# A change to a kernel

A Trainium2 kernel in raw Bass. Each change is traced through the code before it is run; then its result is given, and at the end why.

## The kernel

This version passes the check below. Parts that the changes do not touch are left out, as marked.

~~~python
from contextlib import ExitStack
import concourse.bass as bass
from concourse import mybir
F32, I32, U32, BF16 = mybir.dt.float32, mybir.dt.int32, mybir.dt.uint32, mybir.dt.bfloat16
ALU, ACT, AX = mybir.AluOpType, mybir.ActivationFunctionType, mybir.AxisListType
P = 128
EPS = 1e-5
WIN = 128
GT = 4
GE = GT * P
EA_GROUPS = 4
EA_SLOTS = 3
M_SLOTS = 7
Q_SLOTS = 3
M2_SLOTS = 6
SEL_SLOTS = 3
SG = 3
SPAN = 32
EB = SG * P
HALF = GE // 2
NODE_SLOTS = 3
X_GROUPS = 20
X_FIRST = 8
LEAD = 3
HOT_SLOTS = 3
ROW_SLOTS = 4
SMALLEST = 1e-20
def ceil_div(a, b):
    return -(-a // b)
def build(nc, x, src_main, src_tail, dst_main, dst_tail, dst, ea_main, ea_tail, W1, b1, g1, be1, W2, b2, g2, be2, W3, b3, out):
    N, NF = x.shape
    EF, E = ea_tail.shape[0], dst.shape[0]
    L = W1.shape[1]
    D2 = W2.shape[0]
    assert NF == P and L == 2 * P and D2 == NF + L + 1
    KC = D2 // P
    GF = E // GE
    TAIL = E - GF * GE
    assert 0 < TAIL <= P and src_main.shape[1] == GF * GT and 2 * EF == P
    NG = GF + 1
    TCOLS = GF * GT + 1
    BN_ = 4 * P
    EW = max(TCOLS, 3 * BN_)
    NH = ceil_div(N, P)
    NPAD = max(N + WIN, NH * P, 12628)
    NB = ceil_div(N, BN_)
    XL = 2
    NXL = ceil_div(NB, XL)
    FULL_S = GF // SG
    NS = FULL_S + 1
    assert GF == SG * FULL_S + 1 and GT * SPAN == P
    GC = ceil_div(GT * NS, P)
    EAU = ceil_div(GF, EA_GROUPS)
    assert NH <= P and KC == 3 and NB >= 2
    XG_OVER = 4
    def block_nodes(b):
        return min(BN_, N - b * BN_)
    def tiles_of(b):
        return [(t, b * BN_ + t * P, min(P, N - b * BN_ - t * P)) for t in range(ceil_div(block_nodes(b), P))]
    def halves(b):
        return ceil_div(len(tiles_of(b)), 2)
    def groups_of(s):
        return range(s * SG, min(NG, (s + 1) * SG))
    def tiles_of_set(s):
        return sum(tiles(g) for g in groups_of(s))
    def tiles(g):
        return GT if g < GF else 1
    def rows(g):
        return P if g < GF else TAIL
    SET_NODES = N * SG * GE
    def first_set(b):
        return max(0, b * BN_ * E // SET_NODES - 2)
    def last_set(b):
        return min(NS, ceil_div((b + 1) * BN_ * E, SET_NODES) + 1) if b < NB - 1 else NS
    due = []
    for b in range(NB):
        due.append(max(last_set(b), due[-1] + 5) if due else last_set(b))
    LAST = due[-1] + 10
    PRODUCT_STEP = (8, 9, 11, 12, 14, 15, 17, 18, 20)
    ROW_SET = (4, 7, 7)
# ... lines 81 to 91 left out
    assert len(set(product_at) | set(init_at) | set(odd_at) | set(halves_at)) == (3 * KC + 1 + KC) * NB + len(halves_at)
    assert len(stats_at) == KC * NB and NB <= SPAN and all(init_set[s] == 0 or s < first_set(init_set[s]) + 2 for s in init_set)
    P1_d = nc.dram_tensor("P1_d", (N, L), F32, kind="Internal").ap()
    m_d = nc.dram_tensor("m_d", (NG, P, GT * L), F32, kind="Internal").ap()
    range_d = nc.dram_tensor("range_d", (2 * GC, P), F32, kind="Internal").ap()
    with ExitStack() as ctx:
        def sb(name, shape, dt=F32):
            return ctx.enter_context(nc.sbuf_tensor(name, shape, dt))
        def sem(name):
            return ctx.enter_context(nc.semaphore(name))
# ... lines 102 to 107 left out
        x_all = nodes[:, :].rearrange("p (t f) -> p t f", f=NF)
        hT = [nodes[:, BN_ * b:min(BN_ * b + BN_, NH * P)] for b in range(NB)]
        plane = [sums[:, 0, :], sums[:, 1, :], nodes[:, :]]
        def n1_rows(c, b):
            n, c0 = block_nodes(b), b * BN_
            if c:
                return plane[c][:, c0:c0 + n]
            return sums[:, 0, c0 - BN_:c0 - BN_ + n] if b else spare[:, 0:n]
        taken = [1024 * (M_SLOTS + Q_SLOTS + EA_SLOTS)]
        def early(cols, parts=P):
            a = taken[0]
            taken[0] += cols
            assert taken[0] <= 2 * NPAD
            return flat[0:parts, a:a + cols]
        m_s = [flat[:, 1024 * i:1024 * i + 1024] for i in range(M_SLOTS)]
        q_s = [flat[:, 1024 * (M_SLOTS + i):1024 * (M_SLOTS + i + 1)] for i in range(Q_SLOTS)]
        ea_s = [flat[:, 1024 * (M_SLOTS + Q_SLOTS + i):1024 * (M_SLOTS + Q_SLOTS + i + 1)] for i in range(EA_SLOTS)]
        assert M_SLOTS >= ROW_SLOTS + 2 and ROW_SLOTS * BN_ <= 2048
        p1_s = [m_s[i].rearrange("p (t f) -> p t f", t=4) for i in range(ROW_SLOTS)]
        h_row = [flat[:, 1024 * ROW_SLOTS + BN_ * i:1024 * ROW_SLOTS + BN_ * (i + 1)].rearrange("p (t f) -> p t f", t=4)
                 for i in range(ROW_SLOTS)]
        dst_f = sb("dst_f", [P, TCOLS])
        idx = late[:, 0:TCOLS].bitcast(I32)
# ... lines 131 to 149 left out
        at += P // 2
        assert at <= 1024 * M2_SLOTS + 6 * L and 3 * EW <= 1024 * M2_SLOTS
        late_end = at
        at = 1024 * M2_SLOTS
# ... lines 154 to 170 left out
        o_n = [late[:, BN_ * (3 + i):BN_ * (4 + i)].rearrange("p (t f) -> p t f", t=4) for i in range(NODE_SLOTS)]
        ident = sb("ident", [P, P])
        iota = sb("iota", [P, P])
        ones = sb("ones", [P, P])
# ... lines 175 to 194 left out
        free += [late[:, a:a + GE] for a in range(late_end, late.shape[1] - GE + 1, GE)]
        xg_n = min(len(free), X_GROUPS, GF // 12)
        xg = [free[j].rearrange("p (t f) -> p t f", f=NF) for j in range(xg_n)]
        xg_at = [X_FIRST + j * ((GF - X_FIRST - 2) // xg_n) for j in range(xg_n)]
# ... lines 199 to 207 left out
        win_row = early(3 * NS + 4 + 2 * NB, 1)
        assert max(taken[0], grp_end) <= scratch + (XG_OVER + 1) * GE
        CLEAR = xg_at[min(XG_OVER, xg_n - 1)] + 1
        LOAD, RANGE = CLEAR + 2, CLEAR + 5
        ring = []
        for g in range(NG):
            if g + 2 in xg_no:
                ring.append((True, xg_no[g + 2]))
            ring.append((False, g))
        ring_of = {entry: n for n, entry in enumerate(ring)}
        place_m = {g: ring_of[False, g] % LEAD for g in range(NG)}
        place_T = [ring_of[True, j] % LEAD for j in range(xg_n)]
        TURN = next(g for g in range(RANGE + 2, NG) if place_m[g + 1] == LEAD - 1
                    and not any(h in xg_no for h in range(g - 2, g + 6)))
        SEND, BACK = TURN + 2, TURN + 7
        assert BACK < GF
        rng = sb("rng", [P, 2 * GC])
        slot_no = sb("slot_no", [P, 1])
        off_n = sb("off_n", [P, NS])
        base_i = sb("base_i", [1, NS], I32)
        wide = sb("wide", [1, 1])
        wide_i = sb("wide_i", [1, 1], I32)
        a_col = sb("a_col", [P, 2])
        t_col = sb("t_col", [P, 2])
        pick = sb("pick", [P, 2])
        g1_col, be1_col = sb("g1_col", [P, 2]), sb("be1_col", [P, 2])
        bn_col = sb("bn_col", [P, 6, 2])
        MEAN, VAR, SD, RS, C, INV = range(6)
        cnt_s = sb("cnt_s", [NH, 2, P])
        bn2_st = sb("bn2_st", [P, KC, NB, 6])
        bn2_mv = sb("bn2_mv", [P, KC + 1, 2])
        bn2 = sb("bn2", [P, 4, KC + 1])
        fb_hi, fb_lo, fb_eq = sb("fb_hi", [P, GT]), sb("fb_lo", [P, GT]), sb("fb_eq", [P, GT])
        fb_w, fb_t = sb("fb_w", [P, 1]), sb("fb_t", [P, 1])
        psum = ctx.enter_context(nc.psum_tensor("psum", [P, 8, 512], F32))
        ps_m = [psum[:, i:i + 2, :].rearrange("p a b -> p (a b)") for i in (0, 2, 6)]
        ps_tot, ps_cnt = psum[:, 4, :], psum[:, 5, :]
        ps_fin = psum[:, 0, 0:4].rearrange("p (h v) -> p h v", h=2)
        ps_slot = [psum[:, i, 0:L] for i in range(2)]
        ps_seg = psum[:, 2, 0:2 * WIN]
        ps_bc = psum[:, 3, :]
        ps_odd, ps_bias = psum[:, 6, 0:P], psum[:, 6, 0:KC + 1]
        ps_n = [psum[:, 4 + i, :] for i in range(2)]
        ps_T = psum[:, 7, 0:L]
        s_const = sem("s_const")
        s_w1 = sem("s_w1")
        s_w = sem("s_w")
        s_wp = sem("s_wp")
        s_x = [sem(f"s_x{i}") for i in range(NXL)]
        s_ei = sem("s_ei")
        s_clear, s_grp = sem("s_clear"), sem("s_grp")
        s_idx, s_xg = sem("s_idx"), sem("s_xg")
        s_xmv, s_xsd, s_xr, s_xh, s_xT, s_xTs = (sem(n) for n in ("s_xmv", "s_xsd", "s_xr", "s_xh", "s_xT", "s_xTs"))
        s_ei0 = sem("s_ei0")
        s_v = sem("s_v")
        s_sgn = sem("s_sgn")
        s_lnmv = sem("s_lnmv")
        s_lnsd = sem("s_lnsd")
        s_lnr = sem("s_lnr")
        s_h = sem("s_h")
        s_hT = sem("s_hT")
        s_hTs = sem("s_hTs")
        s_p1m = sem("s_p1m")
        s_p1 = sem("s_p1")
        s_p1w = [sem(f"s_p1w{i}") for i in range(ROW_SLOTS)]
        s_rng, s_rngT, s_rngs, s_rngw, s_rngl = (sem(n) for n in ("s_rng", "s_rngT", "s_rngs", "s_rngw", "s_rngl"))
        s_flag = sem("s_flag")
        s_gat = [sem(f"s_gat{i}") for i in range(M_SLOTS)]
        s_ea = [sem(f"s_ea{i}") for i in range(EA_SLOTS)]
        s_eam = sem("s_eam")
# ... lines 278 to 330 left out
        def row_tiles_dma(eng, dram, sbuf, b, to_sbuf, done):
            n = block_nodes(b)
            full = n // P
            parts = []
            if full:
                parts.append((dram[b * BN_:b * BN_ + full * P, :].rearrange("(t p) f -> p t f", p=P), sbuf[:, 0:full, :]))
            if n % P:
                parts.append((dram[b * BN_ + full * P:b * BN_ + n, :], sbuf[0:n % P, full, :]))
            for d, s in parts:
                eng.dma_start(s if to_sbuf else d, d if to_sbuf else s).then_inc(done, 16)
            return len(parts)
        def row_parts(b):
            n = block_nodes(b)
            return (1 if n // P else 0) + (1 if n % P else 0)
        def windows_free(eng):
            for s in range(M_SLOTS):
                eng.wait_ge(s_mw[s], 16 * len(range(s, NG, M_SLOTS)))
            eng.wait_ge(s_st, NG)
            eng.wait_ge(s_eam, NG)
        def full_and_rest(b):
            tl = tiles_of(b)
            full = sum(1 for q in tl if q[2] == P)
            return ([(0, full, P)] if full else []) + [(q[0], 1, q[2]) for q in tl if q[2] < P]
        def slot_count(b, per, slots=2):
            return 16 * sum(per(i) for i in range(b % slots, b + 1, slots))
        def table_written(eng):
            for b in range(max(0, NB - ROW_SLOTS), NB):
                eng.wait_ge(s_p1w[b % ROW_SLOTS], slot_count(b, row_parts, ROW_SLOTS))
        x_parts = [sum(row_parts(b) for b in range(c * XL, min(NB, c * XL + XL))) for c in range(NXL)]
        W1_LOADS, W_LOADS, COLUMN_LOADS = 6, 6, 10
        @block.sync
        def _(sp):
            for c in range(NXL):
                for b in range(c * XL, min(NB, c * XL + XL)):
                    row_tiles_dma(sp, x, x_all[:, 4 * b:min(4 * b + 4, NH), :], b, True, s_x[c])
                if c == 0:
                    for d, s in [(b1_bc[:, :], b1.partition_broadcast(P)), (W1b_bc[:, :], W1[NF, :].partition_broadcast(P)),
# ... lines 368 to 375 left out
            def load_indices():
                sp.wait_ge(s_ei0, 2)
                sp.dma_start(idx[0:TAIL, TCOLS - 1:], src_tail).then_inc(s_ei, 16)
                sp.dma_start(dst_hi_i[:, 0:TCOLS - 1], dst_main).then_inc(s_ei, 16)
                sp.dma_start(dst_hi_i[0:TAIL, TCOLS - 1:], dst_tail).then_inc(s_ei, 16)
            def load_ranges():
                for c in range(GC):
                    n = min(P, GT * FULL_S - c * P)
                    if n > 0:
                        sp.dma_start(grp_i[0:n, c, :], dst[c * EB * P:(c * P + n) * EB].rearrange("(g e) -> g e", e=EB)).then_inc(s_grp, 16)
                for k in range(GT):
                    row = GT * FULL_S + k
                    end = E if k == GT - 1 else FULL_S * SG * GE + (k + 1) * P
                    sp.dma_start(grp_i[row % P:row % P + 1, row // P, :],
                                 dst[end - EB:end].rearrange("(g e) -> g e", g=1)).then_inc(s_grp, 16)
            def load_ea(u):
                if u >= EA_SLOTS:
                    sp.wait_ge(s_eam, EA_GROUPS * (u - EA_SLOTS + 1))
                a = u * EA_GROUPS * HALF
                n = min(EA_GROUPS * HALF, GF * HALF - a)
                sp.dma_start(ea_s[u % EA_SLOTS][:, 0:n], ea_main[:, a:a + n]).then_inc(s_ea[u % EA_SLOTS], 16)
            for b in range(NB):
                sp.wait_ge(s_p1, b + 1)
                row_tiles_dma(sp, P1_d, p1_s[b % ROW_SLOTS], b, False, s_p1w[b % ROW_SLOTS])
                if b == 0:
                    load_indices()
                    sp.dma_start(ea_t[:, :], ea_tail).then_inc(s_eat, 16)
                for u in range(min(EA_SLOTS, EAU)):
                    if b == min(XL + u, NB - 1):
                        load_ea(u)
            for g in range(NG):
                u = g // EA_GROUPS + 1
                if g % EA_GROUPS == EA_GROUPS - 1 and u + EA_SLOTS - 1 < EAU:
                    load_ea(u + EA_SLOTS - 1)
                sp.wait_ge(s_m, g + 1)
# ... lines 411 to 442 left out
            sp.wait_ge(s_n1s, KC * NB)
            for b in range(min(NODE_SLOTS, NB)):
                row_tiles_dma(sp, x, x_n[b], b, True, s_xn[b])
            for b in range(NB):
# ... lines 447 to 449 left out
                if b + NODE_SLOTS < NB:
                    row_tiles_dma(sp, x, x_n[i], b + NODE_SLOTS, True, s_xn[i])
            for b in range(max(0, NB - NODE_SLOTS), NB):
                sp.wait_ge(s_out[b % NODE_SLOTS], slot_count(b, row_parts, NODE_SLOTS))
        @block.gpsimd
        def _(pool):
            pool.memset(idx[:, TCOLS - 1:], 0).then_inc(s_ei0, 1)
            pool.memset(dst_hi_i[:, TCOLS - 1:], 0).then_inc(s_ei0, 1)
            pool.memset(ident[:, :], 0.0).then_inc(s_const, 1)
            pool.iota(iota[:, :], pattern=[[1, P]], base=0, channel_multiplier=0,
                      allow_small_or_imprecise_dtypes=True).then_inc(s_const, 1)
# ... lines 461 to 465 left out
            pool.wait_ge(s_const, 6)
            pool.affine_select(out=ident[:, :], in_=ident[:, :], compare_op=ALU.not_equal, fill=1.0, base=0,
                               pattern=[[-1, P]], channel_multiplier=1).then_inc(s_const, 1)
            pool.wait_ge(s_idx, 16)
# ... lines 470 to 500 left out
            def scale(b):
                n, c0 = block_nodes(b), b * BN_
                pool.wait_ge(s_scale, b + 1)
                v = sums[:, :, c0:c0 + n]
                pool.tensor_tensor(v, v, scale_bc[:, 0:n].unsqueeze(1).to_broadcast([P, 2, n]), ALU.mult).then_inc(s_n0, 1)
# ... lines 506 to 524 left out
                                       dst_f[:, s * SG * GT:s * SG * GT + n].unsqueeze(2).to_broadcast([P, n, SPAN]),
                                       iota[:, 0:SPAN].unsqueeze(1).to_broadcast([P, n, SPAN]), ALU.subtract).then_inc(s_diff, 1)
            with pool.Else():
                pool.wait_ge(s_B, 1)
                for b in range(NB):
                    scale(b)
        @block.scalar
        def _(act):
            act.dma_start(idx[:, 0:TCOLS - 1], src_main).then_inc(s_idx, 16)
            with nc.allow_non_contiguous_dma(reason="a few hundred parameters, once"):
                for v, c in ((g2, g2c), (be2, be2c), (b2, b2c), (W2[NF, :], W2bc)):
                    act.dma_start(c[:, 0:KC], v[0:KC * P].rearrange("(c p) -> p c", p=P)).then_inc(s_wp, 16)
                    act.dma_start(c[:, KC:], v[KC * P:].partition_broadcast(P)).then_inc(s_wp, 16)
                for v, c in ((g1, g1_col), (be1, be1_col)):
                    act.dma_start(c[:, :], v.rearrange("(h p) -> p h", p=P)).then_inc(s_wp, 16)
            act.wait_ge(s_const, 7)
            def chunk_tiles(c):
                return 4 * XL * c, min(4 * NB, 4 * XL * (c + 1))
            def ln_sqrt(c):
                a, z = chunk_tiles(c)
                act.wait_ge(s_lnmv, c + 1)
                act.activation(ln_r[:, a:z], ln_mv[:, a:z, 1], ACT.Sqrt, bias=eps[:, 0:1]).then_inc(s_lnsd, 1)
            def h_rows(b):
                if b >= ROW_SLOTS:
                    act.wait_ge(s_hT, b - ROW_SLOTS + 1)
                for t, a, r in tiles_of(b):
                    i = 4 * b + t
                    ins = act.activation(h_row[b % ROW_SLOTS][0:r, t, :], x_all[0:r, i, :], ACT.Relu,
                                         bias=ln_b[0:r, i:i + 1], scale=ln_r[0:r, i:i + 1])
                ins.then_inc(s_h, 1)
            def hT_copy(b):
                n = block_nodes(b)
                act.wait_ge(s_hT, b + 1)
                act.activation(hT[b][:, 0:n], psum[:, 6 + b % 2, 0:n], ACT.Copy).then_inc(s_hTs, 1)
            for c in range(min(2, NXL)):
                ln_sqrt(c)
            for b in range(NB):
                c = b // XL
                if b % XL == 0:
                    act.wait_ge(s_lnr, c + 1)
                h_rows(b)
                if b >= 1:
                    hT_copy(b - 1)
                if b % XL == XL - 1 and c + 2 < NXL:
                    ln_sqrt(c + 2)
            hT_copy(NB - 1)
            for g in range(NG):
                r, w = rows(g), tiles(g) * L
                act.wait_ge(s_m, g + 1)
                if g >= Q_SLOTS:
                    act.wait_ge(s_st, g - Q_SLOTS + 1)
                act.activation(q_s[g % Q_SLOTS][0:r, 0:w], m_s[g % M_SLOTS][0:r, 0:w], ACT.Square).then_inc(s_q, 1)
                if g + 8 in xg_no:
                    j = xg_no[g + 8]
                    act.wait_ge(s_xmv, j + 1)
                    act.activation(xg_r[:, 4 * j:4 * j + 4], xg_mv[:, 4 * j:4 * j + 4, 1], ACT.Sqrt,
                                   bias=eps[:, 0:1]).then_inc(s_xsd, 1)
                if g + 7 in xg_no:
                    j = xg_no[g + 7]
                    act.wait_ge(s_xr, j + 1)
                    for k in range(GT):
                        ins = act.activation(xg[j][:, k, :], xg[j][:, k, :], ACT.Relu,
                                             bias=xg_b[:, 4 * j + k:4 * j + k + 1], scale=xg_r[:, 4 * j + k:4 * j + k + 1])
                    ins.then_inc(s_xh, 1)
                if g + 4 in xg_no:
                    j = xg_no[g + 4]
                    act.wait_ge(s_xT, j + 1)
                    act.activation(xg[j][:, :, :], ps_m[place_T[j]][:, 0:GE].rearrange("p (t e) -> p t e", t=GT),
                                   ACT.Copy).then_inc(s_xTs, 1)
            act.wait_ge(s_var, 1)
            act.activation(bn_col[:, SD, :], bn_col[:, VAR, :], ACT.Sqrt, bias=eps[:, 0:1]).then_inc(s_sd, 1)
            def init_block(b):
                n, c0 = block_nodes(b), b * BN_
                act.wait_ge(s_empty, b + 1)
                act.wait_ge(s_tcol, 1)
                for h in range(2):
                    ins = act.activation(sums[:, h, c0:c0 + n], ps_bc[:, 0:n], ACT.Copy, scale=t_col[:, h:h + 1])
                ins.then_inc(s_init, 1)
            def scale_rows(b):
                n = block_nodes(b)
                act.wait_ge(s_inv, sum(halves(i) for i in range(b + 1)))
                if b:
                    act.wait_ge(s_n0, b)
                act.activation(scale_bc[:, 0:n], ps_bc[:, 0:n], ACT.Copy).then_inc(s_scale, 1)
            def node_rows(b, c):
                n, c0 = block_nodes(b), b * BN_
                act.wait_ge(s_n1, KC * b + (KC if c else 1))
                if c:
                    act.wait_ge(s_oddacc, b + 1)
                act.wait_ge(s_b2, 1)
                act.activation(n1_rows(c, b), ps_n[(KC * b + c) % 2][:, 0:n], ACT.Identity, bias=b2c[:, c:c + 1]).then_inc(s_n1s, 1)
            def copy_odd():
                act.wait_ge(s_oddacc, NB)
                act.activation(odd_row[:, :], ps_odd, ACT.Copy).then_inc(s_oddrow, 1)
            windows_free(act)
            act.wait_ge(s_cnt, NG)
# ... lines 621 to 623 left out
            with act.If_eq(flag, 0):
                def place_slots(s):
                    if s >= 2:
                        act.wait_ge(s_place, s - 1)
                    act.activation(dist[:, s % 2, :], iota[:, 0:WIN], ACT.Abs, bias=off_n[:, s:s + 1]).then_inc(s_dist, 1)
                    act.wait_ge(s_dist, s + 1)
                    if s >= 3:
                        act.wait_ge(s_seg, s - 2)
                    act.activation(place[:, s % 3, :], dist[:, s % 2, :], ACT.Relu,
                                   bias=ones[:, 0:1], scale=-1.0).then_inc(s_place, 1)
                def select_slots(s):
                    v = sel[:, s % SEL_SLOTS, 0:tiles_of_set(s), :]
                    act.wait_ge(s_diff, s + 1)
                    act.activation(v, v, ACT.Abs).then_inc(s_far, 1)
                    act.wait_ge(s_far, s + 1)
                    act.activation(v, v, ACT.Relu, bias=ones[:, 0:1], scale=-1.0).then_inc(s_sel, 1)
                select_slots(0)
                place_slots(0)
                for s in range(LAST):
# ... lines 643 to 651 left out
                    if s < NS:
                        act.wait_ge(s_l1, groups_of(s)[-1] + 1)
                        if s >= 2:
                            act.wait_ge(s_seg, s - 1)
                        act.activation(slot_s[:, s % 2, :], ps_slot[s % 2], ACT.Copy).then_inc(s_slot, 1)
                copy_odd()
            with act.Else():
# ... lines 659 to 670 left out
            for b in range(NB):
                n, half = block_nodes(b), 2 * P if b == 0 else BN_
                for a in range(0, n, half):
                    for c in range(KC):
                        v = n1_rows(c, b)[:, a:min(n, a + half)]
                        ins = act.activation(v, v, ACT.Relu, bias=bn2[:, 3, c:c + 1], scale=bn2[:, 2, c:c + 1])
                    ins.then_inc(s_r2, 1)
# ... lines 678 to 682 left out
        def _(dve):
            steps = [0]
            def step(ins):
                steps[0] += 1
                ins.then_inc(s_v, 1)
                dve.wait_ge(s_v, steps[0])
            dve.wait_ge(s_const, 7)
            def ln_stats(c):
                lo, hi = c * XL, min(NB, c * XL + XL)
                dve.wait_ge(s_x[c], 16 * x_parts[c])
                tl = [(4 * b + t, r) for b in range(lo, hi) for t, _, r in tiles_of(b)]
                for i, r in tl:
                    ins = dve.bn_stats(ln_st[0:r, i, :], x_all[0:r, i, :])
                step(ins)
                for i, r in tl:
                    ins = dve.bn_aggr(ln_mv[0:r, i, :], ln_st[0:r, i, :])
                ins.then_inc(s_lnmv, 1)
            def ln_scale(c):
                a, z = 4 * XL * c, min(4 * NB, 4 * XL * (c + 1))
                dve.wait_ge(s_lnsd, c + 1)
                step(dve.reciprocal(ln_r[:, a:z], ln_r[:, a:z]))
                dve.scalar_tensor_tensor(ln_b[:, a:z], ln_mv[:, a:z, 0], -1.0, ln_r[:, a:z],
                                         ALU.mult, ALU.mult).then_inc(s_lnr, 1)
            dve.memset(ln_mv[:, :, :], 0.0)
            step(dve.memset(odd_col[:, :, :], 0.0))
            ln_stats(0)
            dve.wait_ge(s_w1, 16 * W1_LOADS)
            step(dve.tensor_scalar(sgn[:, :], g1_bc[:, :], 0.0, 2.0, ALU.is_ge, ALU.mult))
# ... lines 711 to 715 left out
            def table_rows(b):
                dve.wait_ge(s_p1m, b + 1)
                if b >= ROW_SLOTS:
                    dve.wait_ge(s_p1w[b % ROW_SLOTS], slot_count(b - ROW_SLOTS, row_parts, ROW_SLOTS))
                for t, _, r in tiles_of(b):
                    if t % 2 == 0:
                        n2 = min(2, len(tiles_of(b)) - t)
                        if all(q[2] == P for q in tiles_of(b)[t:t + n2]):
                            parts = [(t, n2, P)]
                        else:
                            parts = [(q[0], 1, q[2]) for q in tiles_of(b)[t:t + n2]]
                        for t0, m, rr in parts:
                            ins = dve.tensor_tensor(
                                p1_s[b % ROW_SLOTS][0:rr, t0:t0 + m, :],
                                ps_m[b % 2][0:rr, t0 * L:(t0 + m) * L].rearrange("p (t f) -> p t f", f=L),
                                b1_bc[0:rr, :].unsqueeze(1).to_broadcast([rr, m, L]), ALU.add)
                ins.then_inc(s_p1, 1)
            def split_destinations():
                dve.wait_ge(s_ei, 48)
                dve.tensor_copy(dst_f[:, :], dst_hi_i[:, :])
                step(dve.tensor_scalar(dst_lo_i[:, :], dst_hi_i[:, :], P - 1, None, ALU.bitwise_and))
                step(dve.tensor_scalar(dst_hi_i[:, :], dst_hi_i[:, :], P.bit_length() - 1, None,
                                       ALU.logical_shift_right))
                dve.tensor_copy(dst_hi, dst_hi_i[:, :])
                step(dve.tensor_copy(dst_lo, dst_lo_i[:, :]))
            def clear_ranges():
                dve.memset(grp_i, 0).then_inc(s_clear, 1)
            def group_destinations():
                dve.wait_ge(s_grp, 16 * (ceil_div(GT * FULL_S, P) + GT))
                step(dve.tensor_copy(grp_f, grp_i))
            def group_range():
                step(dve.tensor_reduce(rng[:, 0:GC], grp_f, AX.X, ALU.min))
                dve.tensor_reduce(rng[:, GC:], grp_f, AX.X, ALU.max).then_inc(s_rng, 1)
            def node_bias():
                dve.wait_ge(s_w, 16 * W_LOADS)
                dve.wait_ge(s_wp, 16 * COLUMN_LOADS)
                dve.scalar_tensor_tensor(b2c[:, :], W2bc[:, :], bcol[:, 0:1], b2c[:, :], ALU.mult, ALU.add).then_inc(s_sgn, 1)
                dve.scalar_tensor_tensor(g1_col[:, :], g1_col[:, :], -1.0, g1_col[:, :], ALU.mult, ALU.max).then_inc(s_abs, 1)
            ln_scale(0)
            for c in range(1, min(4, NXL)):
                ln_stats(c)
                if c == 1:
                    ln_scale(c)
            beside = [node_bias, split_destinations]
            for b in range(NB):
                c = b // XL
                table_rows(b)
                if b % XL == XL - 1:
                    if c + 2 < NXL:
                        ln_scale(c + 2)
                    if c + 4 < NXL:
                        ln_stats(c + 4)
                elif c >= 1 and beside:
                    beside.pop(0)()
            for piece in beside:
                piece()
            def turned_ranges():
                dve.wait_ge(s_rngT, 1)
                dve.tensor_copy(rngT[:, :], psum[0:2 * GC, 7, 0:P]).then_inc(s_rngs, 1)
            def windows_of_groups():
                dve.wait_ge(s_rngl, 32)
                dve.wait_ge(s_slotno, GT)
                low, high = rng_row[:, 0:GT * NS], rng_row[:, GC * P:GC * P + GT * NS]
                win_low, win_high, most = win_row[:, 0:NS], win_row[:, NS:2 * NS], win_row[:, 3 * NS:3 * NS + 4]
                step(dve.tensor_reduce(win_low, low.rearrange("p (s k) -> p s k", k=GT), AX.X, ALU.min))
                dve.tensor_copy(base_i[:, :], win_low)
                step(dve.tensor_reduce(win_high, high.rearrange("p (s k) -> p s k", k=GT), AX.X, ALU.max))
                step(dve.tensor_tensor(high, high, low, ALU.subtract))
                step(dve.tensor_tensor(win_high, win_high, win_low, ALU.subtract))
                step(dve.tensor_reduce(most[:, 0:1], high, AX.X, ALU.max))
                step(dve.tensor_reduce(most[:, 1:2], win_high, AX.X, ALU.max))
                order = win_row[:, 3 * NS + 4:3 * NS + 4 + 2 * NB]
                step(dve.memset(order, -1.0))
                for b in range(NB):
                    if last_set(b) < NS:
                        f = last_set(b)
                        dve.tensor_scalar(order[:, b:b + 1], win_low[:, f:f + 1], -1.0, float(BN_ * (b + 1)), ALU.mult, ALU.add)
                    if first_set(b):
                        f = first_set(b) - 1
                        dve.tensor_scalar(order[:, NB + b:NB + b + 1], win_low[:, f:f + 1], float(WIN - BN_ * b), None, ALU.add)
                step(dve.tensor_tensor(win_high[:, 0:NS - 1], win_low[:, 0:NS - 1], win_low[:, 1:NS], ALU.subtract))
                step(dve.tensor_reduce(most[:, 2:3], win_high[:, 0:NS - 1], AX.X, ALU.max))
                step(dve.tensor_reduce(most[:, 3:4], order, AX.X, ALU.max))
                step(dve.tensor_scalar(most[:, 2:4], most[:, 2:4], 0.5, None, ALU.is_ge))
                step(dve.tensor_scalar(most[:, 0:1], most[:, 0:1], float(SPAN), None, ALU.is_ge))
                step(dve.tensor_scalar(most[:, 1:2], most[:, 1:2], float(WIN), None, ALU.is_ge))
                step(dve.tensor_reduce(wide[:, :], most, AX.X, ALU.max))
                dve.tensor_copy(wide_i[:, :], wide[:, :])
                step(dve.tensor_reduce(win_bc, base_bc[:, 0:GT * NS].rearrange("p (s k) -> p s k", k=GT), AX.X, ALU.min))
                base4 = base_bc[:, 0:GT * NS].rearrange("p (s k) -> p s k", k=GT)
                for k in range(GT):
# ... lines 807 to 818 left out
            def one_hot(g):
                if g >= HOT_SLOTS:
                    dve.wait_ge(s_cnt, g - HOT_SLOTS + 1)
                r = rows(g)
                for k in range(tiles(g)):
                    j = GT * g + k
                    dve.tensor_scalar(hot_hi[0:r, g % HOT_SLOTS, k, 0:NH], iota_b[0:r, 0:NH], dst_hi[0:r, j:j + 1], None, ALU.is_equal)
                    ins = dve.tensor_scalar(hot_lo[0:r, g % HOT_SLOTS, k, :], iota_b[0:r, :], dst_lo[0:r, j:j + 1], None, ALU.is_equal)
                ins.then_inc(s_hot, 1)
            def gathered_stats(j):
                dve.wait_ge(s_xg, 16 * GT * xg_n)
                for k in range(GT):
                    ins = dve.bn_stats(xg_st[:, k, :], xg[j][:, k, :])
                step(ins)
                for k in range(GT):
                    ins = dve.bn_aggr(xg_mv[:, 4 * j + k, :], xg_st[:, k, :])
                ins.then_inc(s_xmv, 1)
            def gathered_scale(j):
                r = xg_r[:, 4 * j:4 * j + 4]
                dve.wait_ge(s_xsd, j + 1)
                step(dve.reciprocal(r, r))
                dve.scalar_tensor_tensor(xg_b[:, 4 * j:4 * j + 4], xg_mv[:, 4 * j:4 * j + 4, 0], -1.0, r,
                                         ALU.mult, ALU.mult).then_inc(s_xr, 1)
            def gathered_before(g):
                return 16 * sum(tiles(i) for i in range(g % M_SLOTS, g + 1, M_SLOTS) if i not in xg_no)
# ... lines 844 to 864 left out
            dve.wait_ge(s_cnt, NG)
            step(dve.tensor_scalar(cnt_s[:, 1, :], ps_cnt[0:NH, 0:P], 1.0, None, ALU.max))
            dve.tensor_scalar(cnt_s[:, 0, :], ps_cnt[0:NH, 0:P], 0.5, None, ALU.is_lt)
            dve.reciprocal(cnt_s[:, 1, :], cnt_s[:, 1, :]).then_inc(s_cnts, 1)
# ... lines 869 to 875 left out
            step(dve.tensor_tensor(var, ps_fin[:, :, 1], var, ALU.subtract))
            dve.tensor_scalar(var, var, 0.0, None, ALU.max).then_inc(s_var, 1)
            dve.wait_ge(s_sd, 1)
            step(dve.reciprocal(rs, sd))
            step(dve.tensor_tensor(a_col[:, :], g1_col[:, :], rs, ALU.mult))
            step(dve.tensor_tensor(c, a_col[:, :], mean, ALU.mult))
            step(dve.tensor_tensor(c, be1_col[:, :], c, ALU.subtract))
            step(dve.tensor_scalar(a_col[:, :], a_col[:, :], SMALLEST, None, ALU.max))
            step(dve.reciprocal(inv, a_col[:, :]))
            dve.scalar_tensor_tensor(t_col[:, :], c, -1.0, inv, ALU.mult, ALU.mult).then_inc(s_tcol, 1)
            dve.wait_ge(s_tcol, 1)
            for h in range(2):
                dve.tensor_scalar(diag[:, h, :], ident[:, :], t_col[:, h:h + 1], None, ALU.mult).then_inc(s_diag, 1)
            dve.wait_ge(s_T, 1)
            flag = dve.alloc_register("wide_dve")
            dve.load(flag, wide_i[0:1, 0:1])
            def clip(slot, r, nt):
                v = slot[0:r, 0:nt * L].rearrange("p (k f) -> p k f", f=L)
                return dve.tensor_tensor(v, v, ps_T[0:r, :].unsqueeze(1).to_broadcast([r, nt, L]), ALU.max)
            def columns():
                for h in range(2):
                    ins = dve.tensor_scalar(W2s[:, 1 + h, :], W2s[:, 1 + h, :], a_col[:, h:h + 1], None, ALU.mult)
                ins.then_inc(s_w2, 1)
                dve.wait_ge(s_w2, 1)
                dve.tensor_copy(odd_col[:, :, SPAN - 1:SPAN], W2s[:, :, KC * P:]).then_inc(s_oddw, 1)
            def shift_bias():
                windows_free(dve)
                dve.memset(sums[:, :, N:max(N + WIN, NH * P)], 0.0).then_inc(s_pad, 1)
                dve.wait_ge(s_pad, 1)
                dve.wait_ge(s_biasm, 1)
                dve.tensor_tensor(b2c[:, :], b2c[:, :], ps_bias, ALU.subtract).then_inc(s_b2, 1)
            def statistics(b, c):
                n, c0 = block_nodes(b), b * BN_
                dve.wait_ge(s_n1s, KC * b + c + 1)
                dve.bn_stats(bn2_st[:, c, b, :], n1_rows(c, b)).then_inc(s_bst, 1)
            def aggregate():
                dve.wait_ge(s_bst, KC * NB)
                for c in range(KC):
                    dve.bn_aggr(bn2_mv[:, c, :], bn2_st[:, c, :, :].rearrange("p b s -> p (b s)"))
            with dve.If_eq(flag, 0):
                def add_window(s):
                    at = dve.value_load(base_i[0:1, s:s + 1], min_val=0, max_val=N - 1)
                    dve.wait_ge(s_init, 1 + max(b for b in range(NB) if first_set(b) <= s))
                    dve.wait_ge(s_seg, s + 1)
                    if s:
                        dve.wait_ge(s_add, s)
                    win = sums[:, :, bass.ds(at, WIN)]
                    dve.tensor_tensor(win, win, ps_seg.rearrange("p (h w) -> p h w", h=2), ALU.add).then_inc(s_add, 1)
                for g in range(SG * LAST):
# ... lines 925 to 930 left out
                    if g == 4:
                        shift_bias()
                    if g % SG == 0 and 2 <= g // SG <= NS + 1:
                        add_window(g // SG - 2)
                    if g in stats_at:
                        statistics(*stats_at[g])
                aggregate()
            with dve.Else():
                def group(g, r, nt, first):
# ... lines 940 to 950 left out
                    with dve.Fori(0, NH) as w:
# ... lines 952 to 962 left out
                        win = sums[:, :, bass.ds(w * P, P)]
                        dve.tensor_tensor(win, win, psum[:, 0, 0:2 * P].rearrange("p (h w) -> p h w", h=2),
                                          ALU.add).then_inc(fb_add, 1)
                        dve.wait_ge(fb_add, i + 1)
# ... lines 967 to 985 left out
            dve.wait_ge(s_oddm, 1)
            step(dve.tensor_scalar(odd_sum[:, 2:4], psum[:, 3, 0:2], 1.0 / N, None, ALU.mult))
            dve.tensor_tensor(bn2_mv[:, KC, 0:1], odd_sum[:, 2:3], b2c[:, KC:], ALU.add)
            step(dve.tensor_tensor(odd_sum[:, 2:3], odd_sum[:, 2:3], odd_sum[:, 2:3], ALU.mult))
            step(dve.tensor_tensor(odd_sum[:, 3:4], odd_sum[:, 3:4], odd_sum[:, 2:3], ALU.subtract))
            dve.tensor_scalar(bn2_mv[:, KC, 1:2], odd_sum[:, 3:4], 0.0, None, ALU.max).then_inc(s_v2, 1)
            dve.wait_ge(s_sd2, 1)
            step(dve.reciprocal(bn2[:, 1, :], bn2[:, 0, :]))
            step(dve.tensor_tensor(bn2[:, 2, :], g2c[:, :], bn2[:, 1, :], ALU.mult))
            step(dve.tensor_tensor(bn2[:, 3, :], bn2[:, 2, :], bn2_mv[:, :, 0], ALU.mult))
            dve.tensor_tensor(bn2[:, 3, :], be2c[:, :], bn2[:, 3, :], ALU.subtract).then_inc(s_c2, 1)
            dve.wait_ge(s_oddr, 2)
            for b in range(NB):
                i = b % NODE_SLOTS
                dve.wait_ge(s_n2, b + 1)
                if b >= NODE_SLOTS:
                    dve.wait_ge(s_out[i], slot_count(b - NODE_SLOTS, row_parts, NODE_SLOTS))
                for t, _, r in tiles_of(b):
                    ins = dve.scalar_tensor_tensor(o_n[i][0:r, t, :], W3o_bc[0:r, :], odd[0:r, SPAN * t + b:SPAN * t + b + 1],
                                                   psum[0:r, b % 4, t * P:(t + 1) * P], ALU.mult, ALU.add)
                ins.then_inc(s_oterm, 1)
                dve.wait_ge(s_oterm, b + 1)
                for t0, m, r in full_and_rest(b):
                    v = o_n[i][0:r, t0:t0 + m, :]
                    ins = dve.tensor_tensor(v, v, b3_bc[0:r, :].unsqueeze(1).to_broadcast([r, m, NF]), ALU.add)
                ins.then_inc(s_bias, 1)
                dve.wait_ge(s_bias, b + 1)
                dve.wait_ge(s_xn[i], slot_count(b, row_parts, NODE_SLOTS))
                for t0, m, r in full_and_rest(b):
                    v = o_n[i][0:r, t0:t0 + m, :]
                    ins = dve.scalar_tensor_tensor(v, v, 0.0, x_n[i][0:r, t0:t0 + m, :], ALU.max, ALU.add)
                ins.then_inc(s_o, 1)
        @block.tensor
        def _(pe):
            pe.wait_ge(s_const, 7)
            pe.wait_ge(s_sgn, 1)
            def turn(b):
                pe.wait_ge(s_h, b + 1)
                if b >= 2:
                    pe.wait_ge(s_hTs, b - 1)
                for t, _, r in tiles_of(b):
                    ins = pe.transpose(psum[:, 6 + b % 2, t * P:t * P + r], h_row[b % ROW_SLOTS][0:r, t, :], ident[0:r, 0:r])
                ins.then_inc(s_hT, 1)
            def table(b):
                pe.wait_ge(s_hTs, b + 1)
                if b >= 2:
                    pe.wait_ge(s_p1, b - 1)
                for t, _, r in tiles_of(b):
                    ins = pe.matmul(ps_m[b % 2][0:r, t * L:(t + 1) * L], hT[b][:, t * P:t * P + r], W1a[:, :],
                                    start=True, stop=True)
                ins.then_inc(s_p1m, 1)
            for b in range(NB):
                turn(b)
                if b >= 1:
                    table(b - 1)
            table(NB - 1)
            pe.wait_ge(s_p1, NB)
            def stats(g):
                pe.wait_ge(s_q, g + 1)
                r, m, q = rows(g), m_s[g % M_SLOTS], q_s[g % Q_SLOTS]
                last = GF - 1
                if g < GF:
                    pe.matmul(ps_tot[0:32, :], ones[:, 0:32], m[:, 0:2 * L], start=(g == 0), stop=False, skip_group_check=True)
                    pe.matmul(ps_tot[32:64, :], ones[:, 0:32], m[:, 2 * L:], start=(g == 0), stop=(g == last), skip_group_check=True)
                    pe.matmul(ps_tot[64:96, :], ones[:, 0:32], q[:, 0:2 * L], start=(g == 0), stop=False, skip_group_check=True)
                    ins = pe.matmul(ps_tot[96:128, :], ones[:, 0:32], q[:, 2 * L:], start=(g == 0), stop=(g == last), skip_group_check=True)
                else:
                    pe.matmul(ps_tot[0:32, 0:L], ones[0:r, 0:32], m[0:r, 0:L], start=False, stop=True, skip_group_check=True)
                    ins = pe.matmul(ps_tot[64:96, 0:L], ones[0:r, 0:32], q[0:r, 0:L], start=False, stop=True, skip_group_check=True)
                ins.then_inc(s_st, 1)
            def counts(g):
                pe.wait_ge(s_hot, g + 1)
                r = rows(g)
                for k in range(tiles(g)):
                    ins = pe.matmul(ps_cnt[0:NH, 0:P], hot_hi[0:r, g % HOT_SLOTS, k, 0:NH], hot_lo[0:r, g % HOT_SLOTS, k, :],
                                    start=(g == 0 and k == 0), stop=(g == NG - 1), skip_group_check=True)
                ins.then_inc(s_cnt, 1)
            def buffer_free(entry):
                if ring_of[entry] >= LEAD:
                    gathered, i = ring[ring_of[entry] - LEAD]
                    pe.wait_ge(s_xTs if gathered else s_m, i + 1)
            def turn_gathered(j):
                buffer_free((True, j))
                pe.wait_ge(s_xh, j + 1)
                for k in range(GT):
                    ins = pe.transpose(ps_m[place_T[j]][:, k * P:(k + 1) * P], xg[j][:, k, :], ident[:, :])
                ins.then_inc(s_xT, 1)
            pe.wait_ge(s_hTs, NB)
            pe.wait_ge(s_sgn, 2)
            for g in range(NG):
# ... lines 1076 to 1081 left out
                if g < GF:
# ... lines 1083 to 1087 left out
                    for k in (0, 2, 1, 3):
                        lo, a = EF * (k // 2), (k % 2) * P
                        ins = pe.matmul(ps_m[place_m[g]][:, k * L:(k + 1) * L], ea[lo:lo + EF, a:a + P], W1c[lo:lo + EF, :],
                                        start=True, stop=g not in xg_no, skip_group_check=True)
                        if g in xg_no and k >= 2:
                            for i in (k - 2, k):
                                ins = pe.matmul(ps_m[place_m[g]][:, i * L:(i + 1) * L], xg[xg_no[g]][:, i, :], W1a[:, :],
# ... lines 1095 to 1103 left out
                if g == TURN:
                    pe.wait_ge(s_rng, 1)
                    buffer_free((False, g + 1))
                    pe.transpose(psum[0:2 * GC, 7, 0:P], rng[:, :], ident[:, :]).then_inc(s_rngT, 1)
            counts(NG - 2)
            stats(NG - 3)
# ... lines 1110 to 1124 left out
            def window(nt, r, slot, sel_k, width, bank_ap, done):
                for k in range(nt):
                    for h in range(2):
                        ins = pe.matmul(bank_ap[:, h * width:(h + 1) * width],
                                        slot[0:r, k * L + h * P:k * L + (h + 1) * P], sel_k(k)[0:r, :],
                                        start=(k == 0 and h == 0), stop=(k == nt - 1), skip_group_check=True)
                ins.then_inc(done, 1)
            def node_bias():
                pe.wait_ge(s_w2, 1)
                for c in range(KC + 1):
                    for h in range(2):
                        w = W2s[:, 1 + h, c * P:(c + 1) * P] if c < KC else W2s[:, 1 + h, KC * P:].to_broadcast([P, P])
                        ins = pe.matmul(ps_bias[:, c:c + 1], w, t_col[:, h:h + 1], start=(h == 0), stop=(h == 1))
                ins.then_inc(s_biasm, 1)
            def spread(row, b, t0, nt):
                for t, _, r in tiles_of(b)[t0:t0 + nt]:
                    ins = pe.matmul(ps_bc[:, t * P:t * P + r], ident[0:NH, 4 * b + t:4 * b + t + 1].to_broadcast([NH, P]),
                                    row[:, 0:r], start=True, stop=True)
                return ins
            def empty_nodes(b, scaled):
                pe.wait_ge(s_cnts, 1)
                if b:
                    pe.wait_ge(s_init, b)
                if scaled:
                    pe.wait_ge(s_scale, scaled)
                spread(cnt_s[:, 0, :], b, 0, 4).then_inc(s_empty, 1)
            def inverse_counts(b, h, started):
                pe.wait_ge(s_init, started)
                if b:
                    pe.wait_ge(s_scale, b)
                spread(cnt_s[:, 1, :], b, 2 * h, 2).then_inc(s_inv, 1)
            def odd_rows(b, k):
                pe.wait_ge(s_oddw, 1)
                pe.wait_ge(s_b2, 1)
                if k:
                    pe.wait_ge(s_n0, b + 1)
                v = (nodes, plane[0], plane[1])[k]
                for t, a, r in tiles_of(b):
                    ins = pe.matmul(ps_odd[t * SPAN:(t + 1) * SPAN, 0:r], odd_col[:, k, SPAN - 1 - b:2 * SPAN - 1 - b],
                                    v[:, a:a + r], start=(b == 0 and k == 0), stop=(b == NB - 1 and k == KC - 1),
                                    skip_group_check=True)
                if k == KC - 1:
                    ins.then_inc(s_oddacc, 1)
            def product(b, u):
                n, c0, c, k = block_nodes(b), b * BN_, u // KC, u % KC
                unit = KC * b + c
                if k == 0 and unit >= 2:
                    pe.wait_ge(s_n1s, unit - 1)
                if u == 1:
                    pe.wait_ge(s_n0, b + 1)
                v = (nodes, plane[0], plane[1])[k]
                ins = pe.matmul(ps_n[unit % 2][:, 0:n], W2s[:, k, c * P:(c + 1) * P], v[:, c0:c0 + n], start=(k == 0), stop=(k == 2))
                if k == 2:
                    ins.then_inc(s_n1, 1)
# ... lines 1179 to 1181 left out
            with pe.If_eq(flag, 0):
                def slot_sums(g):
# ... lines 1184 to 1190 left out
                    for k in range(tiles(g)):
                        j = k if g < GF else GT - 1
                        last = g == groups_of(s)[-1] or (g == GF - 1 and k < GT - 1)
                        ins = pe.matmul(ps_slot[s % 2][j * SPAN:(j + 1) * SPAN, :], sel[0:r, s % SEL_SLOTS, i * GT + k, :],
                                        m2_s[g % M2_SLOTS][0:r, k * L:(k + 1) * L], start=(i == 0), stop=last,
                                        skip_group_check=True)
                    ins.then_inc(s_l1, 1)
                def node_sums(s):
                    pe.wait_ge(s_slot, s + 1)
                    pe.wait_ge(s_place, s + 1)
                    if s:
                        pe.wait_ge(s_add, s)
                    for h in range(2):
                        ins = pe.matmul(ps_seg[:, h * WIN:(h + 1) * WIN], slot_s[:, s % 2, h * P:(h + 1) * P],
                                        place[:, s % 3, :], start=True, stop=True)
                    ins.then_inc(s_seg, 1)
                for g in range(SG * LAST):
                    if g < NG:
                        slot_sums(g)
                    if g == 2:
                        node_bias()
                    if g % SG == 1 and 0 < g // SG <= NS:
                        node_sums(g // SG - 1)
                    if g in init_at:
# ... lines 1215 to 1221 left out
            with pe.Else():
# ... lines 1223 to 1225 left out
                with pe.Fori(0, GF) as g:
                    with pe.Fori(0, NH) as w:
                        pe.wait_ge(fb_s, g * NH + w + 1)
                        window(GT, P, fb_m_s, lambda k: fb_sel[:, k, :], P, psum[:, 0, :], fb_pe)
                with pe.Fori(0, NH) as w:
                    pe.wait_ge(fb_s, w + (GF * NH + 1))
                    window(1, TAIL, fb_m_s, lambda k: fb_sel[:, k, :], P, psum[:, 0, :], fb_pe)
                for b in range(NB):
                    for h in range(halves(b)):
# ... lines 1235 to 1240 left out
            pe.wait_ge(s_n1s, KC * NB)
            pe.transpose(ps_n[0][:, 0:P], odd_row[:, :], ident[:, :]).then_inc(s_oddT, 1)
            pe.wait_ge(s_odd, 1)
            pe.matmul(psum[:, 3, 0:2], ones[:, :], odd_sum[:, 0:2], start=True, stop=True).then_inc(s_oddm, 1)
            pe.wait_ge(s_n1s, KC * NB)
            for b in range(NB):
# ... lines 1247 to 1256 left out
def kernel(x, src, dst, edge_attr_64, L0_gnn_u, L0_gnn_W1, L0_gnn_b1, L0_gnn_g1, L0_gnn_be1, L0_gnn_W2,
# ... lines 1258 to 1263 left out
    def spread(v):
        whole = full // (SG * GE) * (SG * GE)
        w = v[:whole].reshape((-1, GT, SG, P) + v.shape[1:]).swapaxes(1, 2).reshape((whole,) + v.shape[1:])
        return np.concatenate([w, v[whole:full]])
    def columns(v):
        return np.ascontiguousarray(spread(v).reshape(-1, P).T), np.ascontiguousarray(v[full:].reshape(-1, 1))
# ... lines 1270 to 1283 left out
    aps = {k: nc.dram_tensor(f"in_{k}", v.shape, mybir.dt.from_np(v.dtype), kind="ExternalInput").ap()
           for k, v in arrays.items()}
    o = nc.dram_tensor("out", arrays["x"].shape, F32, kind="ExternalOutput").ap()
# ... lines 1287 to 1290 left out
~~~

## The check

Each version is built for the chip and then run in the instruction-level simulator with its race detector on. The run must end, and the outputs must be finite and agree with the reference within bounds. A version can fail by a data race, a semaphore race, a deadlock, NaN or inf, wrong values, a read of memory that it has not written, or a refusal by the build. The simulator fills memory that was never written with NaN and refuses most reads of bytes that still belong to an earlier tile.

## Change 1, to the kernel above

~~~diff
--- before.py
+++ after.py
@@ -22,6 +22,7 @@
 X_GROUPS = 20
 X_FIRST = 8
 LEAD = 3
+TURN_SLOTS = 4
 HOT_SLOTS = 3
 ROW_SLOTS = 4
 SMALLEST = 1e-20
@@ -241,6 +242,7 @@
         fb_w, fb_t = sb("fb_w", [P, 1]), sb("fb_t", [P, 1])
         psum = ctx.enter_context(nc.psum_tensor("psum", [P, 8, 512], F32))
         ps_m = [psum[:, i:i + 2, :].rearrange("p a b -> p (a b)") for i in (0, 2, 6)]
+        ps_turn = [psum[:, i, :] for i in (6, 7, 4, 5)]
         ps_tot, ps_cnt = psum[:, 4, :], psum[:, 5, :]
         ps_fin = psum[:, 0, 0:4].rearrange("p (h v) -> p h v", h=2)
         ps_slot = [psum[:, i, 0:L] for i in range(2)]
@@ -555,7 +557,7 @@
             def hT_copy(b):
                 n = block_nodes(b)
                 act.wait_ge(s_hT, b + 1)
-                act.activation(hT[b][:, 0:n], psum[:, 6 + b % 2, 0:n], ACT.Copy).then_inc(s_hTs, 1)
+                act.activation(hT[b][:, 0:n], ps_turn[b % TURN_SLOTS][:, 0:n], ACT.Copy).then_inc(s_hTs, 1)
             for c in range(min(2, NXL)):
                 ln_sqrt(c)
             for b in range(NB):
@@ -563,11 +565,14 @@
                 if b % XL == 0:
                     act.wait_ge(s_lnr, c + 1)
                 h_rows(b)
-                if b >= 1:
-                    hT_copy(b - 1)
-                if b % XL == XL - 1 and c + 2 < NXL:
-                    ln_sqrt(c + 2)
-            hT_copy(NB - 1)
+                if b >= 2:
+                    hT_copy(b - 2)
+                if b == 0 and NXL > 2:
+                    ln_sqrt(2)
+                if b % XL == XL - 1 and c + 3 < NXL:
+                    ln_sqrt(c + 3)
+            for b in range(NB - 2, NB):
+                hT_copy(b)
             for g in range(NG):
                 r, w = rows(g), tiles(g) * L
                 act.wait_ge(s_m, g + 1)
@@ -756,13 +761,15 @@
                 ln_stats(c)
                 if c == 1:
                     ln_scale(c)
+            if NXL > 2:
+                ln_scale(2)
             beside = [node_bias, split_destinations]
             for b in range(NB):
                 c = b // XL
                 table_rows(b)
                 if b % XL == XL - 1:
-                    if c + 2 < NXL:
-                        ln_scale(c + 2)
+                    if c + 3 < NXL:
+                        ln_scale(c + 3)
                     if c + 4 < NXL:
                         ln_stats(c + 4)
                 elif c >= 1 and beside:
@@ -1021,10 +1028,10 @@
             pe.wait_ge(s_sgn, 1)
             def turn(b):
                 pe.wait_ge(s_h, b + 1)
-                if b >= 2:
-                    pe.wait_ge(s_hTs, b - 1)
+                if b >= TURN_SLOTS:
+                    pe.wait_ge(s_hTs, b - TURN_SLOTS + 1)
                 for t, _, r in tiles_of(b):
-                    ins = pe.transpose(psum[:, 6 + b % 2, t * P:t * P + r], h_row[b % ROW_SLOTS][0:r, t, :], ident[0:r, 0:r])
+                    ins = pe.transpose(ps_turn[b % TURN_SLOTS][:, t * P:t * P + r], h_row[b % ROW_SLOTS][0:r, t, :], ident[0:r, 0:r])
                 ins.then_inc(s_hT, 1)
             def table(b):
                 pe.wait_ge(s_hTs, b + 1)
@@ -1036,9 +1043,10 @@
                 ins.then_inc(s_p1m, 1)
             for b in range(NB):
                 turn(b)
-                if b >= 1:
-                    table(b - 1)
-            table(NB - 1)
+                if b >= 3:
+                    table(b - 3)
+            for b in range(max(0, NB - 3), NB):
+                table(b)
             pe.wait_ge(s_p1, NB)
             def stats(g):
                 pe.wait_ge(s_q, g + 1)
~~~

### Trace

1. The diff, hunk by hunk.
 - `TURN_SLOTS = 4` is a new constant.
 - `ps_turn` names PSUM banks 6, 7, 4, 5, each [128, 512] fp32.
 - `hT_copy(b)` reads `ps_turn[b % TURN_SLOTS]` instead of bank `6 + b % 2`; it still increments `s_hTs`.
 - The scalar loop copies block b-2 instead of b-1. It runs `ln_sqrt(2)` at b = 0 and `ln_sqrt(c + 3)` at odd b, and two copies follow the loop. Semaphores: `s_lnmv`, `s_lnsd`, `s_hT`, `s_hTs`.
 - The vector queue gains `ln_scale(2)` before the block loop and calls `ln_scale(c + 3)` inside it. Its `ln_stats(c + 4)` keeps its place.
 - `turn(b)` writes four banks and waits for `s_hTs` ≥ b-3 from b = 4.
 - The tensor loop calls `table(b - 3)` after `turn(b)`; three tables follow the loop. Semaphores: `s_h`, `s_hTs`, `s_hT`, `s_p1`, `s_p1m`.

2. Banks. One block fills 4·128 = 512 fp32 columns, 2 KiB, exactly one bank. Blocks 0 to 4 use banks 6, 7, 4, 5, 6. `table` writes `ps_m[b % 2]`, banks 0-1 and 2-3, so turns and tables never share a bank. Transposes write PSUM and the scalar engine reads it, so the operands are legal.

3. Are banks 4 and 5 still in use when `ps_tot` and `ps_cnt` begin? The edge loop comes after `pe.wait_ge(s_p1, NB)` and `pe.wait_ge(s_hTs, NB)`. The second wait covers every scalar read of the turn banks. The first matmuls there use `start=(g == 0)`, and the transposes came earlier on the same queue. Those waits close this question.

4. Is a turn bank overwritten before its copy? `turn(4)` reuses bank 6 and waits `s_hTs` ≥ 1, `hT_copy(0)`. `turn(5)` reuses bank 7 and waits for 2. `turn(8)` waits for 5, the copy of block 4. The count matches the slot distance each time, and all increments come from one queue.

5. Is `h_row` reused too soon? `h_rows(4)` waits `s_hT` ≥ 1, so `turn(0)` has read slot 0. That wait is unchanged and both rings have four slots.

6. Does `hT[b]`, which lies in `nodes` with `x_all`, overwrite rows still needed? `hT_copy(b)` writes columns 512b to 512b+n, the columns of block b's x rows. `h_rows(b)` read them, and `hT_copy(b)` waits for `turn(b)`, which waits `s_h` ≥ b+1. The statistics of that chunk precede its `s_lnr`. The ordering holds.

7. The new early square root and scale. Before its block loop the vector queue runs `ln_stats(0)`, then `ln_scale(0)`, `ln_stats(1)`, `ln_scale(1)`, `ln_stats(2)`, `ln_stats(3)`, bringing `s_lnmv` to 4. The scalar queue runs `ln_sqrt(0)`, `ln_sqrt(1)`, then at b = 0 `h_rows(0)` and `ln_sqrt(2)`, which needs `s_lnmv` ≥ 3. The added `ln_scale(2)` waits `s_lnsd` ≥ 3 and is satisfied. At b = 1 the scalar queue runs `ln_sqrt(3)`, needing `s_lnmv` ≥ 4, which is also reached before the loop. These steps proceed.

8. The next square root, at b = 3. Here c = 1 and `c + 3 = 4`, so after `h_rows(3)` and `hT_copy(1)` the scalar queue meets `act.wait_ge(s_lnmv, 5)`. Who supplies the fifth increment? The pre-loop range is `range(1, min(4, NXL))`, which ends at chunk 3. Chunk 4 comes from `ln_stats(c + 4)` at vector b = 1, c = 0, after `table_rows(1)`.

9. What does `table_rows(1)` need? It executes `dve.wait_ge(s_p1m, 2)`, so `table(1)` must finish. The tensor order is now turn 0, turn 1, turn 2, turn 3, table 0, turn 4, table 1. `table(1)` therefore stands behind `turn(4)`, which executes `pe.wait_ge(s_h, 5)`. The fifth increment of `s_h` comes from `h_rows(4)`, on the scalar queue at b = 4, behind the blocked `ln_sqrt(4)`.

10. The ring closes: scalar `ln_sqrt(4)` waits for vector `ln_stats(4)`; that is behind `table_rows(1)`, waiting for tensor `table(1)`; that is behind `turn(4)`, waiting for scalar `h_rows(4)`, behind `ln_sqrt(4)`. Each link is a wait or program order in one instruction stream. The Trainium skill's architecture overview says each engine has its own instruction stream, synchronised only through semaphores, so no later instruction of a stream gets past its blocked wait to break the ring.

11. Was the ring present earlier? The old scalar queue reached `ln_sqrt(4)` at b = 5, c = 2, with `h_rows(5)` already issued. The old tensor queue ran `table(1)` right after `turn(2)`, needing `s_h` ≥ 3 and `s_hTs` ≥ 2. So `ln_stats(4)` could run first. The change moved the square root two blocks earlier and the table two blocks later.

12. Does the size reach this case? The call `ln_sqrt(4)` needs NXL > 4, so NB ≥ 9 and N > 4096. N is not printed. The 12628 floor in `NPAD`, the cap `NB <= SPAN` of 32 and the room for 20 gathered edge groups suit a graph near ten thousand nodes, about 20 blocks and 10 chunks. A graph of at most 4096 nodes would escape the ring, but seems unlikely.

13. Remaining places. The last copies are NB-2 and NB-1 and the last tables NB-3 to NB-1; each block is handled once. `table(b)` still waits `s_p1` ≥ b-1 before reusing its pair of banks. Lines 711 to 715 are left out and are not relied on.

14. Weighing. The bank rotation and its buffer waits are sound. The ring of step 10 depends on no timing: with more than four chunks all three compute queues stop early in the prologue, before any output. The forecast is a deadlock, with small N as the only reservation.

Verdict before the run: it deadlocks (chance of passing: 4 in 100).

### Result

The version deadlocked.

~~~text
DeadlockException: Deadlock detected!
simulate(): machine quiescent with 18 timeline(s) still parked — deadlock:
  core 0 I-12762: parked on SemWait { wait: SyncWait { sync_type: semaphore, id: 137, ant_name: Some("s_p1m"), wait_mode: sem_ge_imm, wait_value: Some(2), wait_reg: None }, receive_overhead_ns: 7 }
  core 0 I-22441: parked on SemWait { wait: SyncWait { sync_type: semaphore, id: 134, ant_name: Some("s_h"), wait_mode: sem_ge_imm, wait_value: Some(5), wait_reg: None }, receive_overhead_ns: 12 }
  core 0 I-2411: parked on SemWait { wait: SyncWait { sync_type: semaphore, id: 140, ant_name: Some("s_p1w1"), wait_mode: sem_ge_imm, wait_value: Some(96), wait_reg: None }, receive_overhead_ns: 8 }
[cut]
~~~

## Trying a fix

Step 10 found this ring: `s_p1m` ≥ 2 is vector's `table_rows(1)`, and `s_h` ≥ 5 is tensor's `turn(4)`; scalar's `s_lnmv` wait is past the cut. Statistics must run one chunk earlier too, keeping the early square root and deeper turns. `s_p1w1` ≥ 96 is likely downstream.

~~~diff
--- before.py
+++ after.py
@@ -758,5 +758,5 @@
                 dve.scalar_tensor_tensor(g1_col[:, :], g1_col[:, :], -1.0, g1_col[:, :], ALU.mult, ALU.max).then_inc(s_abs, 1)
             ln_scale(0)
-            for c in range(1, min(4, NXL)):
+            for c in range(1, min(5, NXL)):
                 ln_stats(c)
                 if c == 1:
@@ -771,6 +771,6 @@
                     if c + 3 < NXL:
                         ln_scale(c + 3)
-                    if c + 4 < NXL:
-                        ln_stats(c + 4)
+                    if c + 5 < NXL:
+                        ln_stats(c + 5)
                 elif c >= 1 and beside:
                     beside.pop(0)()
~~~

`ln_stats(4)` now precedes the block loop. Later, `ln_sqrt(c + 3)` needs statistics behind `table_rows(2c - 3)`, whose table stands behind `turn(2c)`; scalar has already issued `h_rows(2c)` and the needed copies. Each chunk keeps one call. The earlier statistics read other columns than the `hT` writes and only wait for loads at the head of the sync queue. A fault in left-out prologue lines is the remaining risk. Chance of passing: 91 in 100.

The patched version passed the check.

The pass bears out the ring and its cure; the patched version was not run on a chip. The vector queue now waits for `s_x[4]` before `table_rows(0)`. The cause's "Statistics must run one chunk earlier too" is too strong: moving `ln_stats(c + 4)` in front of `table_rows(b)` would also open the ring. The reading of the `s_p1w1` wait is a guess at left-out lines. Neither hunk was tested alone.

## Why change 1 failed

A wait must not depend on work queued behind it, reached through other queues; the rule comes from the code's waits and program order. The Trainium skill's hang guide names unsatisfiable waits as a cause, so a chip would hang too (not run). Before the change, `ln_sqrt(4)` stood behind `h_rows(5)`, and `table(1)` stood right behind `turn(2)`, so the fifth statistics call could come first.

The trace in hindsight. Steps 8 to 10 decided it, and they hold. Step 12 rested on a guess, since N is not printed; the deadlock settles that doubt, because this ring needs NXL > 4, hence NB ≥ 9. Step 11 names what protected the earlier kernel. The patched version keeps the bank rotation of steps 2 to 4, the early square roots and the deeper turns, and its pass shows no second fault behind the ring that the check can see.

To carry over. When a change moves a stage of a pipeline earlier on one queue, or delays a stage on another, count the increments available before each wait that moved or whose supplier moved, and follow the missing one through every queue to see whether it lies behind that same wait.
